# A change to a kernel

A Trainium2 kernel in raw Bass. Each change is traced through the code before it is run; then its result is given, and at the end why.

## The inputs

From the reference program:

~~~python
kernel_name = 'mk_xattn_seq_d4_seqx_r8_eb9bf3'
~~~

The reference program's inputs, by name, type and shape:

~~~text
x: float32 [8, 100, 256]
ctx_1024: float32 [8, 1444, 128]
pos_1xS: int32 [1, 100]
mask_BxS2_bk0: bool [8, 1444]
mask_BxS_ik0: int32 [8, 100]
L0_xattn_ln_q_g: float32 [256]
L0_xattn_ln_q_b: float32 [256]
L0_xattn_Wq: float32 [256, 1024]
L0_xattn_Wkv: float32 [128, 2048]
L0_xattn_Wo: float32 [1024, 256]
L0_xattn_attn_gate: float32 [1]
L0_xattn_ln_ff_g: float32 [256]
L0_xattn_ln_ff_b: float32 [256]
L0_xattn_W1: float32 [256, 1024]
L0_xattn_W2: float32 [1024, 256]
L0_xattn_ff_gate: float32 [1]
L1_xattn_ln_in_w: float32 [256]
L1_xattn_ln_post_attn_w: float32 [256]
L1_xattn_ln_post_cross_w: float32 [256]
L1_xattn_v_qkv: float32 [256, 768]
L1_xattn_l_qkv: float32 [256, 768]
L1_xattn_v_dense: float32 [256, 256]
L1_xattn_l_dense: float32 [256, 256]
L1_xattn_cq_w: float32 [256, 128]
L1_xattn_ckv_w: float32 [128, 256]
L1_xattn_cdense_w: float32 [128, 256]
L1_xattn_v_gate: float32 [256, 688]
L1_xattn_v_up: float32 [256, 688]
L1_xattn_v_down: float32 [688, 256]
L1_xattn_l_gate: float32 [256, 688]
L1_xattn_l_up: float32 [256, 688]
L1_xattn_l_down: float32 [688, 256]
L2_xattn_W_mem: float32 [256, 128]
L2_xattn_W_gate: float32 [256, 512]
L2_xattn_b_gate: float32 [256]
L2_xattn_norm_w: float32 [256]
L3_xattn_W_mem: float32 [256, 128]
L3_xattn_W_gate: float32 [256, 512]
L3_xattn_b_gate: float32 [256]
L3_xattn_norm_w: float32 [256]
~~~

## The kernel

This version passes the check below. Parts that the changes do not touch are left out, as marked.

~~~python
import numpy as np
import concourse.bass as bass
from concourse import mybir
from contextlib import ExitStack
FP32 = mybir.dt.float32
FP32R = mybir.dt.float32r
U8 = mybir.dt.uint8
I32 = mybir.dt.int32
ALU = mybir.AluOpType
ACT = mybir.ActivationFunctionType
AX = mybir.AxisListType
P = 128
B, S, D = 8, 100, 256
T = B * S
HALF = T // 2
C = D // P
# ... lines 17 to 22 left out
FC1 = -(-FF1 // P)
BIG = 3.0e38
FMAX = 3.4e38
CHUNKS = 12
# ... lines 27 to 34 left out
WIDE = dict(groups=[[128] * 4, [128] * 3, [128] * 3, [128, 128, 64]],
            q_pieces=[(0, 3), (3, 6), (6, 8), (8, 11), (11, 14), (14, 16)],
            tiles=[[c] for c in range(CHUNKS)], ring=3, item_slots=[(0, 8)] * 4, t_slot=3, n_slot=3, bias_slot=6, c_slot=3, rb_slot=8,
            exp_lag=1, rden_slot=1)
NARROW = dict(groups=[[S]], q_pieces=[(0, 1)],
              tiles=[[0, 1, 2, 3], [4, 5, 6, 7], [8, 9], [10, 11]], ring=2, c_slot=1, rb_slot=3,
# ... lines 41 to 46 left out
def batch_counts(a):
    nu = sum(len(g) for g in a["groups"])
    ng, nt, nq = len(a["groups"]), len(a["tiles"]), len(a["q_pieces"])
# ... lines 50 to 61 left out
def build_layers(nc, ins, out):
    ctx = ExitStack()
    with ctx:
# ... lines 65 to 89 left out
        vm = sb("vm", [P, T])
        cossin = sb("cossin", [P, 2, S])
        late = sb("late", [P, SK // 4 + 7])
        tgate = sb("tgate", [P, 2])
# ... lines 94 to 96 left out
        ps = ctx.enter_context(nc.psum_tensor("ps", [P, 8, 512], FP32))
        pthi, ptlo = pt[:, :, 0, :], pt[:, :, 1, :]
        ones = ones_r[:, :].bitcast(FP32)
# ... lines 100 to 111 left out
        xe = work[:, 1536:4736].rearrange("p (e c t) -> p e c t", e=2, c=C)
        xn = work[:, 4736:6336].rearrange("p (c t) -> p c t", c=C)
        xc = work[:, 1536:3136].rearrange("p (c t) -> p c t", c=C)
        rstd = work[:, 7136:7936]
        rmask = work[:, 6336:7136].rearrange("p (e t) -> p e t", e=2)
# ... lines 117 to 119 left out
        wo = wflat[:, 0:2048].rearrange("p (c n) -> p c n", c=8)
        w1 = wflat[:, 2048:4096].rearrange("p (c n) -> p c n", c=C)
        w2 = wflat[:, 4096:6144].rearrange("p (c n) -> p c n", c=8)
# ... lines 123 to 128 left out
        wdown = wflat[:, 5504:8576].rearrange("p (e c n) -> p e c n", e=2, c=FC1)
        gsilu = wflat[:, 8576:9376].rearrange("p (j t) -> p j t", j=2)
        hgu = wflat[:, 9376:9776]
        wcd = wflat[:, 9776:10032]
# ... lines 133 to 140 left out
        big8 = big[:, :].rearrange("p (c t) -> p c t", c=8)
# ... lines 142 to 146 left out
        cT = big[:, T:2 * T]
        qbd1 = big[:, 4 * T:6 * T]
        hexp = big[:, 0:12 * HALF].rearrange("p (e c t) -> p e c t", e=2, c=FC1)
        mc = big[:, 0:2 * T].rearrange("p (c t) -> p c t", c=C)
        gate = big[:, 2 * T:4 * T].rearrange("p (c t) -> p c t", c=C)
        ctxT = xn
# ... lines 153 to 160 left out
        VEC = {n: k for k, n in enumerate(
            ["ln_q_g", "ln_q_b", "ln_ff_g", "ln_ff_b", "ln_in", "ln_cross", "ln_post", "n2", "n3", "b2", "b3"])}
        def raw_ctx(l):
            return raw if len(ATTS[l]["groups"]) > 1 else raw_narrow
        def vcol(name, c):
            return vec[:, 2 * VEC[name] + c:2 * VEC[name] + c + 1]
        A = {n: sem(n) for names in STARTED_BY.values() for n in names}
        passed = {n: sem(f"passed_{n}") for n in ("loads", "scores")}
        load_consts = sem("load_consts")
        load_x = [sem("load_x_first"), sem("load_x_second")]
# ... lines 171 to 181 left out
        consts = sem("consts")
        mean_mm = sem("mean_mm")
        centred = sem("centred")
        squared = sem("squared")
        var_mm = sem("var_mm")
        std_ok = sem("std_ok")
        norm_step = sem("norm_step")
        norm_ok = sem("norm_ok")
        gates_ok = sem("gates_ok")
        DENSE = ["q0", "o0", "f1", "f2", "qk", "rt", "vt", "d1", "cq", "cd", "gu", "dn", "g2", "g3"]
        mm = {n: sem(f"{n}_mm") for n in DENSE}
        ev = {n: sem(f"{n}_ev") for n in DENSE}
        rt_s = sem("rt_s")
        xe_v = sem("xe_v")
        xe_l = sem("xe_l")
        gu_h = sem("gu_h")
        gu_silu = sem("gu_silu")
# ... lines 199 to 228 left out
        def wait(eng, l, name, i, j, k=0):
# ... lines 230 to 236 left out
        def plan(a, k, nxt, after_next=False):
# ... lines 238 to 249 left out
            return [(first + m * slots // n, it) for m, it in enumerate(items)]
# ... lines 251 to 266 left out
        def _(sp):
            for n in STARTED_BY["sync"]:
                sp.sem_inc(A[n], LEAD)
            for t in range(2):
                sp.dma_start(x[:, :, t * HALF:(t + 1) * HALF], ins["xT"][:, :, t * HALF:(t + 1) * HALF])\
                  .then_inc(load_x[t], 16)
            for dst, src in [(vec[:, :], ins["vec"]), (ident[:, :], ins["ident"]),
                             (hmask8[:, :], ins["hmask8"]), (hmask16[:, :], ins["hmask16"]),
                             (tgate[:, :], ins["gates"].partition_broadcast(P)),
                             (postab, ins["postab"]), (pos_i, ins["pos"].partition_broadcast(P)),
                             (tt_i, ins["tt"].partition_broadcast(P))]:
                sp.dma_start(dst, src).then_inc(load_consts, 16)
# ... lines 279 to 281 left out
            def attention_loads(l, ready=None, first=False):
# ... lines 283 to 288 left out
                def load_queries(i, j):
                    b = sp.snap(i * 2 + j)
                    ready(i, j)
# ... lines 292 to 296 left out
                    if l == 0:
                        sp.dma_start(qb[:, j, :].rearrange("p (c t) -> p c t", c=8),
                                     big8[:, :, bass.ds(b * S, S)]).then_inc(A["q_in"], 16)
# ... lines 300 to 340 left out
            sp.wait_ge(consts, 2)
            attention_loads(0, lambda i, j: sp.wait_ge(ev["q0"], 16))
            sp.wait_ge(A["t_mm"], done(0, "t_mm"))
            sp.dma_start(wo, ins["wo"]).then_inc(load_wo, 16)
            sp.dma_start(w1, ins["w1"]).then_inc(load_w12, 16)
            sp.dma_start(w2, ins["w2"]).then_inc(load_w12, 16)
# ... lines 347 to 355 left out
            sp.wait_ge(mm["o0"], 4)
# ... lines 357 to 362 left out
            sp.dma_start(wcd, ins["wcd"]).then_inc(load_cd, 16)
            for g in range(2):
                for e in range(2):
                    sp.dma_start(wgu[:, g, e, :, :], ins["gu"][g, e]).then_inc(load_gu, 16)
            for e in range(2):
                sp.dma_start(wdown[:, e, 0:FC1 - 1, :], ins["down"][e, 0:(FC1 - 1) * P, :]
                             .rearrange("(c p) n -> p c n", p=P)).then_inc(load_down, 16)
                sp.dma_start(wdown[0:FF1 % P, e, FC1 - 1, :], ins["down"][e, (FC1 - 1) * P:FF1, :])\
                  .then_inc(load_down, 16)
            for l in (2, 3):
                if l == 2:
                    sp.wait_ge(mm["cd"], 4)
                else:
                    sp.wait_ge(mm["g2"], 4)
# ... lines 377 to 379 left out
                def ready(i, j):
                    of_first = isinstance(i, int) and (i, j) == (0, 0)
                    if l == 2:
                        sp.wait_ge(ev["dn"], 2 if of_first else 4)
                    else:
                        sp.wait_ge(norm_ok, 14 if of_first else 16)
                attention_loads(l, ready)
                if l == 2:
                    attention_loads(3, first=True)
            for t in range(2):
                sp.wait_ge(norm_ok, 16 + 2 * t + 2)
                sp.dma_start(out[:, :, t * HALF:(t + 1) * HALF], x[:, :, t * HALF:(t + 1) * HALF]).then_inc(stored, 16)
            sp.wait_ge(stored, 32)
        @block.tensor
        def _(pe):
            for n in STARTED_BY["tensor"]:
                pe.sem_inc(A[n], LEAD)
            pe.sem_inc(sa_ctt, LEAD)
            pe.sem_inc(sa_s, LEAD)
            pe.sem_inc(sa_c, LEAD)
            def bank(t, m):
# ... lines 401 to 428 stand in the diff
                            last = pe.matmul(bank(t, m)[0:rows, :], w, v, start=n == 0, stop=n == len(ops) - 1)
                        last.then_inc(mm[name], 1)
            def gate_chunk(l, t, m):
                for n in range(4):
                    last = pe.matmul(bank(t, m), wgate[:, n, m * P:(m + 1) * P],
                                     half((x if n < 2 else mc)[:, n % 2, :], t), start=n == 0, stop=n == 3)
                last.then_inc(mm[f"g{l}"], 1)
            def attention(l):
                a = ATTS[l]
                groups, tiles, ring = a["groups"], a["tiles"], a["ring"]
                nu = sum(len(g) for g in groups)
                nq, nt, ngr = len(a["q_pieces"]), len(tiles), len(groups)
                def q_piece(i, j, xq):
                    p = j % 2
# ... lines 443 to 451 left out
                    dst = ps[:, xq % 3, :]
                    if l == 0:
                        h0, h1 = a["q_pieces"][xq]
                        for n in range(h0, h1):
                            h = head_at(n)
                            r = DH0 * (h % 2)
                            last = pe.matmul(dst[:, (n - h0) * S:(n - h0 + 1) * S], wk0[r:r + DH0, h // 2, :],
                                             qb[r:r + DH0, p, (h // 2) * S:(h // 2 + 1) * S], start=True, stop=True)
                    elif l == 1:
                        last = pe.matmul(dst[:, 0:c1 - c0], wck, qbd1[:, c0:c1], start=True, stop=True)
                    else:
                        for c in range(C):
                            last = pe.matmul(dst[:, 0:S], wmem[:, c, :], qb[:, p, c * S:(c + 1) * S],
                                             start=c == 0, stop=c == C - 1)
                    last.then_inc(A["q_mm"], 1)
                def s_piece(i, j, g, u, jj):
# ... lines 468 to 483 left out
                    dst = ps[0:m, jj, 0:k1 - k0]
                    for r, (w, v) in enumerate([(qhi, thi), (qhi, tlo), (qlo, thi)]):
                        last = pe.matmul(dst, w[:, p, col:col + m], v[:, p, k0:k1], start=r == 0, stop=r == 2)
                    last.then_inc(A["s_mm"], 1)
                def t_tile(i, j, k, c):
# ... lines 489 to 492 left out
                    dst = ps[:, 3 + tt % ring, :]
                    off = 0
                    for ch in tiles[c]:
                        kr, ks = chunk_rows(ch), chunk_start(ch)
                        for u, rows in enumerate(groups[k]):
                            src = wide[0:rows, slot_of(a, k, u, j), ks:ks + kr]
                            last = pe.transpose(dst[0:kr, off:off + rows], src, ident[0:rows, 0:rows])
                            off += rows
                    last.then_inc(A["t_mm"], 1)
                def pv_tile(i, j, k, c):
# ... lines 503 to 509 left out
                    for n, ch in enumerate(tiles[c]):
                        kr = chunk_rows(ch)
                        if ngr == 1:
                            cols = slice(n * w, (n + 1) * w)
                            products = [(2 * w, nhi, pt[0:kr, tt % ring, :, cols]), (w, nlo, pthi[0:kr, tt % ring, cols])]
                            for r, (cw, lh, rh) in enumerate(products if ch == 0 else products[::-1]):
                                last = pe.matmul(ps[:, 6, 0:cw], lh[0:kr, p, ch, :], rh,
                                                 start=ch == 0 and r == 0, stop=ch == CHUNKS - 1 and r == 1)
                            continue
                        for r, (lh, rh) in enumerate([(nhi, pthi), (nhi, ptlo), (nlo, pthi)]):
# ... lines 520 to 523 left out
                def rb(i, j, k):
# ... lines 525 to 530 left out
                    for u, rows in enumerate(groups[k]):
                        for r, d in enumerate((diag_hi, diag_lo)):
# ... lines 533 to 562 left out
                def step(i, j, k, nxt, before=None, after_next=False):
                    last = k == ngr - 1
                    items = plan(a, k, nxt, after_next)
                    for s in range(nt + 2):
# ... lines 567 to 573 left out
                        if before is not None and s - a["c_slot"] in range(a["c_pieces"]):
# ... lines 575 to 591 left out
                    with pe.Fori(0, B // 2 - 1) as i:
                        for j in range(2):
                            for k in range(1, ngr):
                                step(i, j, k, True)
                            step(i, j + 1, 0, True, before=(i, j))
                    for j in range(2):
                        for k in range(1, ngr):
                            step(B // 2 - 1, j, k, j == 0)
                        if j == 0:
                            step(B // 2 - 1, 1, 0, False, before=(B // 2 - 1, 0))
                else:
                    with pe.Fori(0, B // 2 - 2) as i:
                        for j in range(2):
                            step(i, j + 1, 0, True, before=(i, j), after_next=True)
                    for b in (B - 3, B - 2, B - 1):
# ... lines 607 to 613 stand in the diff
                    pe.wait_ge(load_w0, 48)
            dense("q0", 8, lambda t, m: [(wq[:, c, m * P:(m + 1) * P], half(xn[:, c, :], t)) for c in range(C)], ready)
            pe.wait_ge(ev["q0"], 16)
            pe.wait_ge(pos_ok, 5)
            for n in range(2):
                last = pe.matmul(ps[:, 7, n * S:(n + 1) * S], postab[:, n * P:(n + 1) * P], onehot, start=True, stop=True)
            last.then_inc(cossin_mm, 1)
            attention(0)
# ... lines 622 to 637 stand in the diff
                pe.wait_ge(xe_l, t + 1)
                pe.wait_ge(load_qkv, 48)
            dense("qk", 4, lambda t, m: experts(wqkv, t, m), ready)
            def ready(t):
                pe.wait_ge(ev["qk"], 4 * t + 4)
                pe.wait_ge(load_rot, 32)
            dense("rt", 4, lambda t, m: [(rot, half(qk[:, m, :], t))], ready)
            for b in range(B):
                pe.wait_ge(rt_s, b + 1)
                for n in range(4):
                    e, c = n // 2, n % 2
                    last = pe.matmul(ps[0:S, b, 0:D], xe[:, e, c, b * S:(b + 1) * S], wqkv[:, e, c, 2 * D:3 * D],
                                     start=n == 0, stop=n == 3)
                last.then_inc(mm["vt"], 1)
# ... lines 652 to 680 left out
            pe.wait_ge(ev["vt"], 8)
# ... lines 682 to 685 left out
            with pe.Fori(0, B // 2 - 1) as i:
                for j in (1, 2):
                    sa_scores(i, j + 1)
                    sa_transposes(i, j)
                    sa_turn(i, j - 1)
                    sa_values(i, j)
            sa_transposes(B // 2 - 1, 1)
            sa_turn(B // 2 - 1, 0)
            sa_values(B // 2 - 1, 1)
            for t in range(2):
                if t == 0:
                    pe.wait_ge(load_d1, 32)
                    pe.wait_ge(sa_m, LEAD + 4 * B)
                else:
# ... lines 700 to 710 stand in the diff
            pe.wait_ge(ev["cq"], 2)
            pe.wait_ge(wcv_ok, 1)
            pe.wait_ge(load_w1att, 32)
            attention(1)
# ... lines 715 to 722 stand in the diff
                pe.wait_ge(xe_l, 4 + t + 1)
                for m in range(FC1):
                    rows = min(P, FF1 - m * P)
                    if m >= 2:
                        pe.wait_ge(gu_h, t * FC1 + m - 1)
                    for g in range(2):
                        for n in range(4):
                            e, c = n // 2, n % 2
                            last = pe.matmul(ps[0:rows, 4 * t + (2 * m + g) % 4, 0:HALF],
                                             wgu[:, g, e, c, m * P:m * P + rows], half(xe[:, e, c, :], t),
                                             start=n == 0, stop=n == 3)
# ... lines 734 to 743 stand in the diff
                    last.then_inc(mm["dn"], 1)
            for l in (2, 3):
                pe.wait_ge(load_w23, 48 * (l - 1))
                if l == 2:
                    pe.wait_ge(ev["dn"], 4)
                else:
                    pe.wait_ge(norm_ok, 14)
                attention(l)
# ... lines 752 to 758 stand in the diff
                act.sem_inc(A[n], LEAD)
            act.sem_inc(sa_e, LEAD)
            act.sem_inc(sa_pt, LEAD)
            act.sem_inc(sa_out, LEAD)
            def bank(t, m):
                return ps[:, 4 * t + m % 4, 0:HALF]
            def tok(ap, t):
                return ap[:, :, t * HALF:(t + 1) * HALF]
            def norm(n, centre, eps):
                table(ACT.Sqrt)
                for t in range(2):
                    if centre:
                        act.wait_ge(centred, 2 * n + t + 1)
                        src = xc
                    else:
# ... lines 774 to 780 stand in the diff
                       .then_inc(std_ok, 1)
            def table(func):
                act.activation(warm[:, 0:1], eps5[:, 0:1], func)
            def x_ready(n, t):
                if n == 2:
                    act.wait_ge(ev["f2"], 2 * t + 2)
                elif n == 3:
                    act.wait_ge(ev["d1"], 2 * t + 2)
                elif n == 4:
                    act.wait_ge(ev["cd"], 2 * t + 2)
                else:
                    act.wait_ge(fuse, 4 * (n - 5) + 2 * t + 2)
            def attention(l):
                a = ATTS[l]
                groups, tiles, ring = a["groups"], a["tiles"], a["ring"]
                nt, ngr = len(tiles), len(groups)
                scale = 1.0 if l < 2 else D ** -0.5
# ... lines 798 to 808 left out
                def pt_hi(i, j, k, c):
                    tt = k * nt + c
                    kr = chunk_rows(tiles[c][0])
                    w = sum(groups[k]) * len(tiles[c])
# ... lines 813 to 821 left out
                def c_out(i, j, xq):
                    b = i * 2 + j
                    wait(act, l, "c_mm", i, j, xq + 1)
                    if l == 0:
                        dst, w = big8[:, 4 * xq:4 * xq + 4, bass.ds(b * S, S)], 4
                    elif l == 1:
                        dst, w = cT[:, bass.ds(b * S, S)].unsqueeze(1), 1
                    else:
                        dst, w = mc[:, :, bass.ds(b * S, S)], 2
                    act.activation(dst, ps[:, 7, 0:w * S].rearrange("p (c t) -> p c t", c=w), ACT.Copy)\
                       .then_inc(A["c_ev"], 1)
                def step(i, j, k, nxt, before=None, after_next=False):
# ... lines 834 to 836 left out
                    for s in range(nt + 2):
# ... lines 838 to 845 left out
                        if before is not None and s - a["c_slot"] in range(a["c_pieces"]):
# ... lines 847 to 875 left out
            act.wait_ge(consts, 1)
            norm(0, True, eps5)
            act.wait_ge(consts, 3)
            for t in range(2):
                for m in range(8):
                    act.wait_ge(mm["q0"], 8 * t + m + 1)
                    act.activation(big8[:, m, t * HALF:(t + 1) * HALF], bank(t, m), ACT.Copy, scale=DH0 ** -0.5)\
                       .then_inc(ev["q0"], 1)
            act.wait_ge(load_consts, 16 * 8)
            act.activation(tgate[:, :], tgate[:, :], ACT.Tanh).then_inc(gates_ok, 1)
# ... lines 886 to 889 left out
            norm(1, True, eps5)
            for t in range(2):
                for m in range(8):
                    act.wait_ge(mm["f1"], 8 * t + m + 1)
                    act.activation(big8[:, m, t * HALF:(t + 1) * HALF], bank(t, m), ACT.Gelu).then_inc(ev["f1"], 1)
            norm(2, False, eps6)
            for t in range(2):
                for m in range(4):
                    act.wait_ge(mm["qk"], 4 * t + m + 1)
                    act.activation(qk[:, m, t * HALF:(t + 1) * HALF], bank(t, m), ACT.Copy,
                                   scale=HD1 ** -0.5 if m < C else 1.0).then_inc(ev["qk"], 1)
            for b in range(B):
                act.wait_ge(mm["vt"], b + 1)
                act.activation(vtok[:, b, :], ps[0:S, b, 0:D], ACT.Copy).then_inc(ev["vt"], 1)
# ... lines 904 to 928 left out
            norm(3, False, eps6)
            for t in range(2):
                act.wait_ge(mm["cq"], t + 1)
                act.activation(cq[:, t * HALF:(t + 1) * HALF], bank(t, 0), ACT.Copy, scale=float(np.float32(CHD1 ** -0.5)))\
                   .then_inc(ev["cq"], 1)
            attention(1)
            norm(4, False, eps6)
            for t in range(2):
                for m in range(FC1):
                    rows = min(P, FF1 - m * P)
                    act.wait_ge(mm["gu"], 2 * (t * FC1 + m) + 1)
                    if t * FC1 + m >= 2:
                        act.wait_ge(gu_h, t * FC1 + m - 1)
                    act.activation(gsilu[0:rows, m % 2, :], ps[0:rows, 4 * t + (2 * m) % 4, 0:HALF], ACT.Silu)\
                       .then_inc(gu_silu, 1)
            for l in (2, 3):
                attention(l)
                name = f"g{l}"
                for t in range(2):
                    for m in range(C):
                        act.wait_ge(mm[name], 2 * t + m + 1)
                        act.activation(gate[:, m, t * HALF:(t + 1) * HALF], bank(t, m), ACT.Sigmoid,
                                       bias=vcol(f"b{l}", m)).then_inc(ev[name], 1)
                norm(l + 3, False, eps6)
        @block.vector
        def _(dve):
            for n in STARTED_BY["vector"]:
                dve.sem_inc(A[n], LEAD)
            for s_ in (sa_m, sa_x, sa_sub, sa_den, sa_ct):
                dve.sem_inc(s_, LEAD)
            steps = [0]
            def chain(ins):
                steps[0] += 1
                ins.then_inc(norm_step, 1)
                dve.wait_ge(norm_step, steps[0])
            def bank(t, m):
                return ps[:, 4 * t + m % 4, 0:HALF]
            def tok(ap, t):
                return ap[:, :, t * HALF:(t + 1) * HALF]
            def both(ap):
# ... lines 969 to 1014 stand in the diff
                nu = sum(len(g) for g in groups)
                nt, ngr = len(tiles), len(groups)
                scale = 1.0 if l < 2 else D ** -0.5
                def t_hi(i, j):
                    wait(dve, l, "s_mm", i, j - 1, 0)
                    wait(dve, l, "raw_t", i, j, 16)
                    dve.tensor_copy(thi[:, j % 2, :], raw[:, 0:SK]).then_inc(A["t_hi"], 1)
                def n_hi(i, j):
                    wait(dve, l, "pv_mm", i, j - 1, 0)
                    wait(dve, l, "raw_n", i, j, 32)
                    dve.tensor_copy(nhi[:, j % 2, :, :], raw_ctx(l).rearrange("p (c d) -> p c d", c=CHUNKS)).then_inc(A["n_hi"], 1)
                def t_lo(i, j):
                    wait(dve, l, "t_hi", i, j, 1)
                    dve.tensor_tensor(tlo[:, j % 2, :], raw[:, 0:SK], thi[:, j % 2, :].bitcast(FP32), ALU.subtract)\
                       .then_inc(A["t_lo"], 1)
                def make_bias(i, j):
                    if l == 0:
                        wait(dve, l, "raw_m", i, j, 16)
                        dve.tensor_scalar(bias[:, j % 2, :], mask_u8, BIG, -BIG, ALU.mult, ALU.add)\
                           .then_inc(A["bias"], 1)
                def q_lo(i, j, xq):
                    c0, c1 = q_cols(a, xq)
                    wait(dve, l, "q_hi", i, j, xq + 1)
                    dve.scalar_tensor_tensor(qlo[:, j % 2, c0:c1], ps[:, xq % 3, 0:c1 - c0], scale,
                                             qhi[:, j % 2, c0:c1].bitcast(FP32), ALU.mult, ALU.subtract)\
                       .then_inc(A["q_lo"], 1)
                def s_neg(i, j, g, u, jj):
# ... lines 1042 to 1053 left out
                    dve.tensor_tensor_reduce(out=wide[0:m, s, k0:k1], in0=ps[0:m, jj, 0:k1 - k0],
                                             in1=bias[0:m, j % 2 if l == 0 else 0, k0:k1], scale=-1.0, scalar=FMAX,
                                             op0=ALU.add, op1=ALU.min, accum_out=negmin3[0:m, s, jj:jj + 1])\
# ... lines 1057 to 1062 left out
                def rden(i, j, g, part):
# ... lines 1064 to 1066 left out
                    if part == 0:
                        wait(dve, l, "p_exp", i, j, unit_index(a, g, len(groups[g]) - 1) + 1)
                        ins_ = dve.reciprocal(rdn[0:m, s:e], den[0:m, s:e])
# ... lines 1070 to 1072 left out
                    else:
                        wait(dve, l, "rden", i, j, 3 * g + 2)
                        ins_ = dve.tensor_tensor(rdn_lo[0:m, s:e], rdn[0:m, s:e], rdn_hi[0:m, s:e].bitcast(FP32),
                                                 ALU.subtract)
                    ins_.then_inc(A["rden"], 1)
                def pt_lo(i, j, k, c):
                    tt = k * nt + c
                    kr = chunk_rows(tiles[c][0])
                    w = sum(groups[k]) * len(tiles[c])
                    wait(dve, l, "pt_hi", i, j, tt + 1)
                    dve.tensor_tensor(ptlo[0:kr, tt % ring, 0:w], ps[0:kr, 3 + tt % ring, 0:w],
                                      pthi[0:kr, tt % ring, 0:w].bitcast(FP32), ALU.subtract).then_inc(A["pt_lo"], 1)
                def o_ev(i, j, k):
# ... lines 1086 to 1090 left out
                    if ngr > 1:
                        wait(dve, l, "rb_sb", i, j, k + 1)
                        dve.tensor_tensor(outT[:, c0:c0 + w], ps[:, 6, 0:w], rbc[:, 0:w], ALU.mult)\
# ... lines 1094 to 1097 left out
                    dve.tensor_tensor(both_parts, ps[:, 6, 0:2 * w].rearrange("p (r q) -> p r q", r=2),
                                      rbc[:, 0:w].unsqueeze(1).to_broadcast([P, 2, w]), ALU.mult).then_inc(A["o_ev"], 1)
                    wait(dve, l, "o_ev", i, j, 1)
                    dve.tensor_tensor(outT[:, 0:w], both_parts[:, 0, :], both_parts[:, 1, :], ALU.add)\
# ... lines 1102 to 1143 left out
                    q_lo(0, 0, xq)
                for u in range(len(groups[0])):
                    for jj in range(3):
                        s_neg(0, 0, 0, u, jj)
                    nmax(0, 0, 0, u)
                n_hi(0, 0)
                if ngr == 1:
                    q_lo(0, 1, 0)
                    t_hi(0, 1)
                    t_lo(0, 1)
                with dve.Fori(0, B // 2 - 1) as i:
                    for j in range(2):
                        for k in range(ngr):
                            step(i, j, k, True, True)
# ... lines 1158 to 1170 stand in the diff
                    n = 4 * t + m
                    q4 = qk[:, m, t * HALF:(t + 1) * HALF].rearrange("p (b s) -> p b s", s=S)
                    r4 = rotated[:, n % 2, :].rearrange("p (b s) -> p b s", s=S)
                    cos4 = cossin[:, 0, :].unsqueeze(1).to_broadcast([P, 4, S])
                    sin4 = cossin[:, 1, :].unsqueeze(1).to_broadcast([P, 4, S])
                    dve.wait_ge(mm["rt"], n + 1)
                    if n >= 2:
                        dve.wait_ge(rope, 2 * (n - 1))
                    dve.tensor_tensor(r4, bank(t, m).rearrange("p (b s) -> p b s", s=S), sin4, ALU.mult).then_inc(rt_s, 1)
                    dve.tensor_tensor(q4, q4, cos4, ALU.mult).then_inc(rope, 1)
                    dve.wait_ge(rope, 2 * n + 1)
                    dve.wait_ge(rt_s, n + 1)
                    dve.tensor_tensor(q4, q4, r4, ALU.add).then_inc(rope, 1)
            def sa_soft(i, j):
                s_ = sself[:, j % 2, :, :]
                smax = rstat[:, j % 2, 0:HEADS]
                for n in range(4):
# ... lines 1188 to 1190 left out
                    dve.tensor_tensor(s_[:, 4 * n:4 * n + 4, :],
                                      ps[0:S, n, 0:4 * S].rearrange("p (h q) -> p h q", h=4),
                                      causal.unsqueeze(1).to_broadcast([S, 4, S]), ALU.add).then_inc(sa_m, 1)
# ... lines 1194 to 1196 left out
                dve.tensor_tensor(s_, s_, smax.unsqueeze(2).to_broadcast([S, HEADS, S]), ALU.subtract).then_inc(sa_sub, 1)
            def sa_norm(i, j):
                ssum, srec = rstat[:, j % 2, HEADS:2 * HEADS], rstat[:, j % 2, 2 * HEADS:3 * HEADS]
                dve.wait_ge(sa_e, i * 2 + (LEAD + j + 1))
                dve.tensor_reduce(ssum, sself[:, j % 2, :, :], AX.X, ALU.add).then_inc(sa_den, 1)
                dve.wait_ge(sa_den, i * 4 + (LEAD + 2 * j + 1))
                dve.reciprocal(srec, ssum).then_inc(sa_den, 1)
# ... lines 1204 to 1206 left out
                dve.tensor_tensor(ctok.rearrange("p (h d) -> p h d", h=HEADS),
                                  ps[0:S, 6, 0:D].rearrange("p (h d) -> p h d", h=HEADS),
                                  srec.unsqueeze(2).to_broadcast([S, HEADS, HD1]), ALU.mult).then_inc(sa_ct, 1)
            sa_soft(0, 0)
            with dve.Fori(0, B // 2 - 1) as i:
                for j in range(2):
                    sa_soft(i, j + 1)
                    sa_norm(i, j)
            sa_soft(B // 2 - 1, 1)
            for t in range(2):
                if t == 1:
                    sa_norm(B // 2 - 1, 0)
                    sa_norm(B // 2 - 1, 1)
                dve.wait_ge(sa_out, LEAD + 4 * t + 4)
# ... lines 1221 to 1231 stand in the diff
                    n = t * FC1 + m
                    rows = min(P, FF1 - m * P)
                    dve.wait_ge(mm["gu"], 2 * n + 2)
                    dve.wait_ge(gu_silu, n + 1)
                    if n >= 1:
                        dve.wait_ge(ev["gu"], n)
                    dve.tensor_tensor(hgu[0:rows, :], ps[0:rows, 4 * t + (2 * m + 1) % 4, 0:HALF],
                                      gsilu[0:rows, m % 2, :], ALU.mult).then_inc(gu_h, 1)
                for m in range(C):
                    dve.wait_ge(mm["dn"], 2 * t + m + 1)
                    xs = x[:, m, t * HALF:(t + 1) * HALF]
                    dve.tensor_tensor(xs, bank(t, m), xs, ALU.add).then_inc(ev["dn"], 1)
            for l in (2, 3):
                attention(l)
                if l == 2:
                    attention(3, first=True)
                name = f"g{l}"
                for t in range(2):
                    for m in range(C):
                        dve.wait_ge(ev[name], 2 * t + m + 1)
                        gs = gate[:, m, t * HALF:(t + 1) * HALF]
                        xs = x[:, m, t * HALF:(t + 1) * HALF]
                        chain(dve.tensor_tensor(gs, gs, mc[:, m, t * HALF:(t + 1) * HALF], ALU.mult))
# ... lines 1255 to 1261 stand in the diff
                pool.sem_inc(A[n], LEAD)
            pool.sem_inc(sa_kbd, LEAD)
            pool.memset(eps5[:, :], 1e-5)
            pool.memset(eps6[:, :], 1e-6)
            pool.memset(ones, 1.0).then_inc(consts, 1)
            pool.memset(raw, 0.0)
            for q in (qhi, qlo):
                pool.memset(q[:, :, HEADS * S:].bitcast(FP32), 0.0)
            pool.memset(vm[:, :], 0.0).then_inc(consts, 1)
            pool.wait_ge(load_consts, 16 * 8)
            pool.tensor_copy(pos_f, pos_i).then_inc(pos_ok, 1)
            pool.wait_ge(pos_ok, 1)
            pool.tensor_scalar(pos_neg, pos_f, 0.0, float(S), ALU.is_lt, ALU.mult).then_inc(pos_ok, 1)
            pool.wait_ge(pos_ok, 2)
            pool.tensor_tensor(pos_f, pos_f, pos_neg, ALU.add).then_inc(pos_ok, 1)
# ... lines 1277 to 1282 left out
            pool.tensor_tensor(vm[:, :].rearrange("p (b s) -> p b s", b=B)[:, :, 0:S - 1],
                               tt_one[:, :, 0:S - 1], tt_one[:, :, 1:S], ALU.mult).then_inc(consts, 1)
            def tok(ap, t):
                return ap[:, :, t * HALF:(t + 1) * HALF]
            def attention(l, first=False):
# ... lines 1288 to 1290 left out
                def t_lo(i, j):
                    wait(pool, l, "t_hi", i, j, 1)
                    pool.tensor_tensor(tlo[:, j % 2, :], raw[:, 0:SK], thi[:, j % 2, :].bitcast(FP32), ALU.subtract)\
                        .then_inc(A["t_lo"], 1)
                def n_lo(i, j):
                    wait(pool, l, "n_hi", i, j, 1)
                    pool.tensor_tensor(nlo[:, j % 2, :, :], raw_ctx(l).rearrange("p (c d) -> p c d", c=CHUNKS),
                                       nhi[:, j % 2, :, :].bitcast(FP32), ALU.subtract).then_inc(A["n_lo"], 1)
                def make_qbd(i, j):
                    if l == 1:
                        wait(pool, l, "q_mm", i, j, 0)
                        pool.tensor_tensor(qbd1.rearrange("p (h q) -> p h q", h=HEADS),
                                           cq[:, bass.ds((i * 2 + j) * S, S)].unsqueeze(1).to_broadcast([P, HEADS, S]),
                                           hmask16[:, :].unsqueeze(2).to_broadcast([P, HEADS, S]), ALU.mult)\
                            .then_inc(A["qbd"], 1)
                def make_diag(i, j, g):
# ... lines 1307 to 1312 left out
                    pool.tensor_tensor(diag_hi[0:m, 0:nu, 0:m], eye, rdn_hi[0:m, s:s + nu].bitcast(FP32)
                                       .unsqueeze(2).to_broadcast([m, nu, m]), ALU.mult)
                    pool.tensor_tensor(diag_lo[0:m, 0:nu, 0:m], eye, rdn_lo[0:m, s:s + nu]
                                       .unsqueeze(2).to_broadcast([m, nu, m]), ALU.mult).then_inc(A["diag"], 1)
# ... lines 1317 to 1342 left out
            def make_kbd(i, j):
# ... lines 1344 to 1346 left out
                for c in range(C):
                    ins_ = pool.tensor_tensor(kbd[:, j, 8 * c:8 * c + 8, :],
                                              qk[:, 2 + c, now].unsqueeze(1).to_broadcast([P, 8, S]),
                                              hmask8[:, :].unsqueeze(2).to_broadcast([P, 8, S]), ALU.mult)
# ... lines 1351 to 1355 left out
            for t in range(2):
                pool.wait_ge(xe_v, 2 + t + 1)
                pool.tensor_tensor(tok(xe[:, 1, :, :], t), tok(ctxT, t), tok(xe[:, 0, :, :], t), ALU.subtract)\
                    .then_inc(xe_l, 1)
# ... lines 1360 to 1365 left out
            pool.wait_ge(ev["cq"], 2)
            attention(1)
            for t in range(2):
                if t == 1:
                    pool.wait_ge(mm["dn"], 2)
                for m in range(FC1):
                    n = t * FC1 + m
                    rows = min(P, FF1 - m * P)
                    pool.wait_ge(gu_h, n + 1)
                    pool.tensor_tensor(hexp[0:rows, 0, m, :], hgu[0:rows, :], vm[0:rows, t * HALF:(t + 1) * HALF],
                                       ALU.mult).then_inc(gu_v, 1)
                    pool.wait_ge(gu_v, n + 1)
                    pool.tensor_tensor(hexp[0:rows, 1, m, :], hgu[0:rows, :], hexp[0:rows, 0, m, :],
                                       ALU.subtract).then_inc(ev["gu"], 1)
            for l in (2, 3):
                if l == 2:
                    pool.wait_ge(mm["gu"], 4 * FC1)
                else:
                    pool.wait_ge(norm_ok, 16)
# ... lines 1385 to 1390 left out
def _constants():
# ... lines 1392 to 1398 left out
    return dict(
# ... lines 1400 to 1402 left out
        causal=np.where(np.tril(np.ones((S, S), bool)), f(0), f(-BIG)).astype(f))
def kernel(**inputs):
# ... lines 1405 to 1411 left out
    vec = [g0("ln_q_g"), g0("ln_q_b"), g0("ln_ff_g"), g0("ln_ff_b"), g1("ln_in_w"), g1("ln_post_cross_w"),
           g1("ln_post_attn_w"), g["L2_xattn_norm_w"], g["L3_xattn_norm_w"], g["L2_xattn_b_gate"], g["L3_xattn_b_gate"]]
    f = np.float32
    arrays = dict(
        xT=g["x"].reshape(T, D).T.reshape(C, P, T).transpose(1, 0, 2), ctx=ctx, ctxT=ctx.transpose(0, 2, 1),
# ... lines 1417 to 1419 left out
        wq=_chunks(g0("Wq")), wk0=_chunks(wkv[:, :F0].T), wv0=wkv[:, F0:], wo=_chunks(g0("Wo")),
        w1=_chunks(g0("W1")), w2=_chunks(g0("W2")),
        qkv=np.stack([_chunks(g1("v_qkv")), _chunks(g1("l_qkv"))]),
        dense1=np.stack([_chunks(g1("v_dense")), _chunks(g1("l_dense"))]),
        wcq=_chunks(g1("cq_w")), wck=ckv[:, :DM].T, wcv=ckv[:, DM:], wcd=g1("cdense_w"),
        gu=np.stack([np.stack([_chunks(g1(e + k)) for e in ("v_", "l_")]) for k in ("gate", "up")]),
# ... lines 1426 to 1439 left out
    return y.transpose(2, 1, 0).reshape(B, S, D)
~~~

## The check

Each version is built for the chip and then run in the instruction-level simulator with its race detector on. The run must end, and the outputs must be finite and agree with the reference within bounds. A version can fail by a data race, a semaphore race, a deadlock, NaN or inf, wrong values, a read of memory that it has not written, or a refusal by the build. The simulator fills memory that was never written with NaN and refuses most reads of bytes that still belong to an earlier tile.

## Change 1, to the kernel above

~~~diff
--- before.py
+++ after.py
@@ -401,28 +401,28 @@
                 return ps[:, 4 * t + m % 4, 0:HALF]
             def half(ap, t):
                 return ap[:, t * HALF:(t + 1) * HALF]
-            def norm(n, centre):
-                if centre:
-                    for t in range(2):
-                        if n == 0:
-                            pe.wait_ge(load_x[t], 16)
-                            pe.wait_ge(consts, 1)
-                        else:
-                            pe.wait_ge(ev["o0"], 2 * t + 2)
-                        for c in range(C):
-                            last = pe.matmul(bank(t, 0), ones, half(x[:, c, :], t), start=c == 0, stop=c == C - 1)
-                        last.then_inc(mean_mm, 1)
-                for t in range(2):
-                    pe.wait_ge(squared, 2 * n + t + 1)
-                    for c in range(C):
-                        last = pe.matmul(bank(t, 1), ones, half(xn[:, c, :], t), start=c == 0, stop=c == C - 1)
-                    last.then_inc(var_mm, 1)
-            def dense(name, tiles, operands, ready):
+            def mean(n, t):
+                if n == 0:
+                    pe.wait_ge(load_x[t], 16)
+                    pe.wait_ge(consts, 1)
+                else:
+                    pe.wait_ge(ev["o0"], 2 * t + 2)
+                for c in range(C):
+                    last = pe.matmul(bank(t, 0), ones, half(x[:, c, :], t), start=c == 0, stop=c == C - 1)
+                last.then_inc(mean_mm, 1)
+            def var(n, t):
+                pe.wait_ge(squared, 2 * n + t + 1)
+                for c in range(C):
+                    last = pe.matmul(bank(t, 1), ones, half(xn[:, c, :], t), start=c == 0, stop=c == C - 1)
+                last.then_inc(var_mm, 1)
+            def dense(name, tiles, operands, ready, between=None):
                 for t in range(2):
                     ready(t)
                     for m in range(tiles):
                         if m >= 4:
                             pe.wait_ge(ev[name], t * tiles + m - 3)
+                        if t == 1 and between:
+                            between(m)
                         ops = operands(t, m)
                         rows = ops[0][0].shape[1]
                         for n, (w, v) in enumerate(ops):
@@ -607,7 +607,10 @@
                         step(b // 2, b % 2, 0, b < B - 1, before=((b - 1) // 2, (b - 1) % 2), after_next=b < B - 2)
                 for xq in range(a["c_pieces"]):
                     c_piece(B // 2 - 1, 1, xq)
-            norm(0, True)
+            for t in range(2):
+                mean(0, t)
+            for t in range(2):
+                var(0, t)
             def ready(t):
                 pe.wait_ge(norm_ok, 2 * t + 2)
                 if t == 0:
@@ -622,16 +625,19 @@
             def ready(t):
                 pe.wait_ge(A["c_ev"], done(0, "c_ev"))
                 pe.wait_ge(load_wo, 16)
-            dense("o0", 2, lambda t, m: [(wo[:, c, m * P:(m + 1) * P], half(big8[:, c, :], t)) for c in range(8)], ready)
-            norm(1, True)
+            dense("o0", 2, lambda t, m: [(wo[:, c, m * P:(m + 1) * P], half(big8[:, c, :], t)) for c in range(8)], ready,
+                  lambda m: mean(1, 0) if m == 0 else var(1, 0))
+            mean(1, 1)
+            var(1, 1)
             def ready(t):
                 pe.wait_ge(norm_ok, 4 + 2 * t + 2)
                 pe.wait_ge(load_w12, 32)
             dense("f1", 8, lambda t, m: [(w1[:, c, m * P:(m + 1) * P], half(xn[:, c, :], t)) for c in range(C)], ready)
             def ready(t):
                 pe.wait_ge(ev["f1"], 8 * t + 8)
-            dense("f2", 2, lambda t, m: [(w2[:, c, m * P:(m + 1) * P], half(big8[:, c, :], t)) for c in range(8)], ready)
-            norm(2, False)
+            dense("f2", 2, lambda t, m: [(w2[:, c, m * P:(m + 1) * P], half(big8[:, c, :], t)) for c in range(8)], ready,
+                  lambda m: var(2, 0) if m == 1 else None)
+            var(2, 1)
             def experts(w, t, m, n=P):
                 return [(w[:, e, c, m * P:m * P + n], half(xe[:, e, c, :], t)) for e in range(2) for c in range(C)]
             def ready(t):
@@ -700,11 +706,13 @@
                     sa_turn(B // 2 - 1, 1)
                 pe.wait_ge(xe_l, 2 + t + 1)
                 for m in range(C):
+                    if t == 1 and m == 1:
+                        var(3, 0)
                     ops = experts(wdn1, t, m)
                     for n, (w, v) in enumerate(ops):
                         last = pe.matmul(bank(t, m), w, v, start=n == 0, stop=n == len(ops) - 1)
                     last.then_inc(mm["d1"], 1)
-            norm(3, False)
+            var(3, 1)
             def ready(t):
                 pe.wait_ge(norm_ok, 8 + 2 * t + 2)
             dense("cq", 1, lambda t, m: [(wcq[:, c, :], half(xn[:, c, :], t)) for c in range(C)], ready)
@@ -715,8 +723,9 @@
             def ready(t):
                 pe.wait_ge(A["c_ev"], done(1, "c_ev"))
                 pe.wait_ge(load_cd, 16)
-            dense("cd", 2, lambda t, m: [(wcd[:, m * P:(m + 1) * P], half(cT, t))], ready)
-            norm(4, False)
+            dense("cd", 2, lambda t, m: [(wcd[:, m * P:(m + 1) * P], half(cT, t))], ready,
+                  lambda m: var(4, 0) if m == 1 else None)
+            var(4, 1)
             for t in range(2):
                 if t == 0:
                     pe.wait_ge(load_gu, 64)
@@ -734,10 +743,11 @@
                         last.then_inc(mm["gu"], 1)
                 if t == 0:
                     pe.wait_ge(load_down, 64)
-                pe.wait_ge(ev["gu"], t * FC1 + FC1)
                 for m in range(C):
                     for n in range(2 * FC1):
-                        e, c = n // FC1, n % FC1
+                        e, c = n % 2, n // 2
+                        if m == 0 and e == 0:
+                            pe.wait_ge(ev["gu"], t * FC1 + c + 1)
                         rows = min(P, FF1 - c * P)
                         last = pe.matmul(bank(t, m), wdown[0:rows, e, c, m * P:(m + 1) * P], hexp[0:rows, e, c, :],
                                          start=n == 0, stop=n == 2 * FC1 - 1)
@@ -752,7 +762,8 @@
                 pe.wait_ge(A["c_ev"], done(l, "c_ev"))
                 for m in range(C):
                     gate_chunk(l, 1, m)
-                norm(l + 3, False)
+                for t in range(2):
+                    var(l + 3, t)
         @block.scalar
         def _(act):
             for n in STARTED_BY["scalar"]:
@@ -774,7 +785,6 @@
                         x_ready(n, t)
                         src = x
                     act.activation(tok(xn, t), tok(src, t), ACT.Square).then_inc(squared, 1)
-                for t in range(2):
                     act.wait_ge(var_mm, 2 * n + t + 1)
                     act.activation(rstd[:, t * HALF:(t + 1) * HALF], bank(t, 1), ACT.Sqrt, bias=eps[:, 0:1],
                                    scale=1.0 / D)\
@@ -969,46 +979,51 @@
                 return ap.unsqueeze(1).to_broadcast([P, C, HALF])
             def half(ap, c, t):
                 return ap[:, c, t * HALF:(t + 1) * HALF]
-            def norm(n, centre, g, bvec, dst=xn, experts=False):
-                if centre:
-                    for t in range(2):
-                        dve.wait_ge(mean_mm, 2 * n + t + 1)
-                        dve.scalar_tensor_tensor(tok(xc, t), both(bank(t, 0)), -1.0 / D, tok(x, t), ALU.mult, ALU.add)\
-                           .then_inc(centred, 1)
-                src = xc if centre else x
-                if n == 0:
-                    dve.wait_ge(load_consts, 16 * 8)
-                for t in range(2):
-                    r = rstd[:, t * HALF:(t + 1) * HALF]
-                    dve.wait_ge(std_ok, 2 * n + t + 1)
-                    chain(dve.reciprocal(r, r))
-                    if experts:
-                        rv, rl = rmask[:, 0, :], rmask[:, 1, :]
-                        chain(dve.tensor_tensor(rv, r, vm[:, t * HALF:(t + 1) * HALF], ALU.mult))
-                        chain(dve.tensor_tensor(rl, r, rv, ALU.subtract))
-                        for e, re in enumerate((rv, rl)):
-                            for c in range(C):
-                                last = dve.scalar_tensor_tensor(xe[:, e, c, t * HALF:(t + 1) * HALF], half(src, c, t),
-                                                                vcol(g, c), re, ALU.mult, ALU.mult)
-                            last.then_inc((xe_v, xe_l)[e], 1)
-                        continue
-                    for c in range(C):
-                        d = half(dst, c, t)
-                        last = dve.scalar_tensor_tensor(d, half(src, c, t), vcol(g, c), r, ALU.mult, ALU.mult)
-                        if bvec is not None:
-                            chain(last)
-                            last = dve.tensor_scalar(d, d, vcol(bvec, c), None, ALU.add)
-                        last.then_inc(norm_ok, 1)
-            def residual(name, gcol=None):
-                for t in range(2):
-                    for m in range(C):
-                        dve.wait_ge(mm[name], 2 * t + m + 1)
-                        xs = x[:, m, t * HALF:(t + 1) * HALF]
-                        if gcol is None:
-                            dve.tensor_tensor(xs, bank(t, m), xs, ALU.add).then_inc(ev[name], 1)
-                        else:
-                            dve.scalar_tensor_tensor(xs, bank(t, m), tgate[:, gcol:gcol + 1], xs, ALU.mult, ALU.add)\
-                               .then_inc(ev[name], 1)
+            def centre(n, t):
+                dve.wait_ge(mean_mm, 2 * n + t + 1)
+                dve.scalar_tensor_tensor(tok(xc, t), both(bank(t, 0)), -1.0 / D, tok(x, t), ALU.mult, ALU.add)\
+                   .then_inc(centred, 1)
+            def norm(n, t, g, bvec=None, src=x, dst=xn, experts=False):
+                r = rstd[:, t * HALF:(t + 1) * HALF]
+                dve.wait_ge(std_ok, 2 * n + t + 1)
+                chain(dve.reciprocal(r, r))
+                if experts:
+                    rv, rl = rmask[:, 0, :], rmask[:, 1, :]
+                    chain(dve.tensor_tensor(rv, r, vm[:, t * HALF:(t + 1) * HALF], ALU.mult))
+                    chain(dve.tensor_tensor(rl, r, rv, ALU.subtract))
+                    for e, re in enumerate((rv, rl)):
+                        for c in range(C):
+                            last = dve.scalar_tensor_tensor(xe[:, e, c, t * HALF:(t + 1) * HALF], half(src, c, t),
+                                                            vcol(g, c), re, ALU.mult, ALU.mult)
+                        last.then_inc((xe_v, xe_l)[e], 1)
+                    return
+                for c in range(C):
+                    d = half(dst, c, t)
+                    last = dve.scalar_tensor_tensor(d, half(src, c, t), vcol(g, c), r, ALU.mult, ALU.mult)
+                    if bvec is not None:
+                        chain(last)
+                        last = dve.tensor_scalar(d, d, vcol(bvec, c), None, ALU.add)
+                    last.then_inc(norm_ok, 1)
+            def residual(name, t, m, gcol=None):
+                dve.wait_ge(mm[name], 2 * t + m + 1)
+                xs = x[:, m, t * HALF:(t + 1) * HALF]
+                if gcol is None:
+                    dve.tensor_tensor(xs, bank(t, m), xs, ALU.add).then_inc(ev[name], 1)
+                else:
+                    dve.scalar_tensor_tensor(xs, bank(t, m), tgate[:, gcol:gcol + 1], xs, ALU.mult, ALU.add)\
+                       .then_inc(ev[name], 1)
+            def residual_norm(name, n, *norm_args, gcol=None, **norm_kwargs):
+                centred_too = norm_kwargs.get("src") is xc
+                for m in range(C):
+                    residual(name, 0, m, gcol)
+                if centred_too:
+                    centre(n, 0)
+                residual(name, 1, 0, gcol)
+                norm(n, 0, *norm_args, **norm_kwargs)
+                residual(name, 1, 1, gcol)
+                if centred_too:
+                    centre(n, 1)
+                norm(n, 1, *norm_args, **norm_kwargs)
             def attention(l, first=False):
                 a = ATTS[l]
                 groups, tiles, ring = a["groups"], a["tiles"], a["ring"]
@@ -1158,13 +1173,15 @@
                 for j in range(2):
                     for k in range(ngr):
                         step(B // 2 - 1, j, k, j == 0)
-            norm(0, True, "ln_q_g", "ln_q_b")
+            for t in range(2):
+                centre(0, t)
+            dve.wait_ge(load_consts, 16 * 8)
+            for t in range(2):
+                norm(0, t, "ln_q_g", "ln_q_b", src=xc)
             attention(0)
             dve.wait_ge(gates_ok, 1)
-            residual("o0", 0)
-            norm(1, True, "ln_ff_g", "ln_ff_b")
-            residual("f2", 1)
-            norm(2, False, "ln_in", None, experts=True)
+            residual_norm("o0", 1, "ln_ff_g", "ln_ff_b", gcol=0, src=xc)
+            residual_norm("f2", 2, "ln_in", gcol=1, experts=True)
             dve.wait_ge(cossin_ok, 1)
             for t in range(2):
                 for m in range(4):
@@ -1221,11 +1238,9 @@
                 dve.tensor_tensor(tok(xe[:, 0, :, :], t), tok(ctxT, t), both(vm[:, t * HALF:(t + 1) * HALF]), ALU.mult)\
                    .then_inc(xe_v, 1)
             attention(1, first=True)
-            residual("d1")
-            norm(3, False, "ln_cross", None)
+            residual_norm("d1", 3, "ln_cross")
             attention(1)
-            residual("cd")
-            norm(4, False, "ln_post", None, experts=True)
+            residual_norm("cd", 4, "ln_post", experts=True)
             attention(2, first=True)
             for t in range(2):
                 for m in range(FC1):
@@ -1255,7 +1270,8 @@
                         if m == 0:
                             dve.wait_ge(mm[name], 2 * t + 2)
                         dve.tensor_tensor(xs, xs, gs, ALU.add).then_inc(fuse, 1)
-                norm(l + 3, False, f"n{l}", None, dst=x)
+                for t in range(2):
+                    norm(l + 3, t, f"n{l}", dst=x)
         @block.gpsimd
         def _(pool):
             for n in STARTED_BY["gpsimd"]:
~~~

### Trace

1. Hunks in order.
- PE norm is split into `mean(n, t)` (bank 4t, `mean_mm`) and `var(n, t)` (bank 4t+1, `var_mm`). `dense` gains `between`, called for t = 1.
- Norm 0 is unrolled with `mean` twice, then `var` twice.
- o0 gets `mean(1,0)` and `var(1,0)` in between, then `mean(1,1)`, `var(1,1)`. f2 gets `var(2,0)`.
- d1 gets `var(3,0)` before its last tile, and cd gets `var(4,0)`.
- The dn loop interleaves e and c, and the single `ev["gu"]` wait becomes one per c.
- Norms 5 and 6 loop over `var`.
- ACT: Square and Sqrt share one t loop.
- DVE: `centre`, per-half `norm`, per-tile `residual` and `residual_norm`. They touch xc, xn, xe, rmask, rstd, x, `centred`, `norm_ok`, `xe_v`, `xe_l` and `ev`.

2. Norm 0, counts. PE runs mean 1, mean 2, then waits `squared` 1. DVE runs both centres before any norm. ACT takes `centred` 1, Square, then waits `var_mm` 1, which PE supplies without needing `squared` 2. Sqrt gives `std_ok` 1. The second trip repeats this with 2. DVE waits for `load_consts` before using `vcol`. No cycle forms.

3. o0 and norm 1. Does the interleaving deadlock? PE issues o0 t=0 (mm 1, 2; banks 0, 1). `mean(1,0)` waits `ev["o0"]` 2, supplied by the two DVE residuals, then writes bank 0 and raises `mean_mm` to 3. PE does tile (1,0) in bank 4, mm 3. `var(1,0)` waits `squared` 3: DVE's `centre(1,0)` needs `mean_mm` 3, and ACT's Square needs `centred` 3. Both are met. DVE then takes `residual(1,0)` at mm 3 and `norm(1,0)` at `std_ok` 3, supplied through `var_mm` 3. PE produces mm 4, `residual(1,1)` follows, ev reaches 4, and `mean(1,1)` supplies `centre(1,1)`. All waits close.

4. Banks and data for the same place. Bank 1 takes `var(1,0)` only after ev 2, so DVE's residual has left it. Bank 4 is rewritten by `mean(1,1)` after ev 4, and bank 5 after `squared` 4, which follows ev 4. The x half read by `centre(1,0)` was finished before `mean_mm` 3, through PE's ev wait. Half 0 of xn is overwritten by the norm after `std_ok` 3, which follows PE's `var_mm` 3. f1 waits `norm_ok` 6 and 8, so banks 0–3 and 4–7 are free of ACT and DVE reads.

5. f2 and norm 2. `var(2,0)` waits `squared` 5, which ACT issues after `ev["f2"]` 2; ACT has all f1 Gelus behind it, and PE's t = 1 `ready` needs them too. The Square writes half 0 of xn, whose f1 readers finished before f2 produced anything. xe half 0 is written while the last f2 tile reads big8 and w2. These are views of big and wflat, while xe is a view of work. Other aliases of work are in left-out lines. The single rmask pair is reused by t = 1 on the same in-order DVE after a chained reciprocal, so those reads precede the rewrite.

6. d1 and norm 3. PE has passed `xe_l` 4 and issued mm 3 before `var(3,0)` waits `squared` 7. ACT reaches norm 3 after its self-attention outputs, which precede `xe_v` 4 anyway. Square for half 0 overwrites the ctxT alias, and both its readers for half 0 precede `xe_l` 3, hence d1 t=0. Half 1 needs ev 4, after `xe_l` 4. This closes on `pe.wait_ge(xe_l, 2 + t + 1)`.

7. cd and norm 4. The shape is as in step 5: `squared` 9 after `ev["cd"]` 2, var in banks 1 and 5. The gu product starts after `xe_l` 5, past the Sqrt read of bank 1. It closes. The `residual_norm` arguments bind: "ln_ff_b" lands in `bvec`, and `src=xc` passes the same object tested with `is xc`.

8. Norms 5 and 6. ACT's Square of half 1 may now coincide with DVE's norm writing half 0 of x, but the columns are disjoint. PE's `var` needs only `squared`, in order. `norm_ok` totals are unchanged.

9. dn: is the operand wait enough? FC1 follows from `wdown` width 3072 = 2·FC1·256, so FC1 = 6. hexp with `12 * HALF` agrees. For c = 0 the wait is `ev["gu"]` ≥ 1, and hexp chunk 0 for both e is written by then. At c = 5 the wait is ≥ 6. Operands are covered, with start at n = 0 and stop at n = 11. The m = 1 pass has all six behind it.

10. dn: is the destination bank free? gu chunk m at t = 0 uses banks (2m)%4 and (2m+1)%4: chunk 0 uses 0 and 1, chunk 3 uses 2 and 3, chunk 4 uses 0 and 1, chunk 5 uses 2 and 3. The dn tile m = 0 goes to `bank(t, 0)`, bank 0. The removed line `pe.wait_ge(ev["gu"], t * FC1 + FC1)` meant that chunk 4 had passed ACT, DVE and Pool before bank 0 was rewritten.

11. What orders it now? Before chunk 4 PE waits `gu_h` ≥ 3, and before chunk 5 `gu_h` ≥ 4, which covers chunks 0–3 only. Then come `load_down` 64 and `ev["gu"]` ≥ 1. None implies `gu_silu` 5. ACT's Silu of chunk 4 reads `ps[0:rows, 4 * t + (2 * m) % 4, 0:HALF]`, bank 0, after `mm["gu"]` ≥ 9. PE's dn matmul with `start=True` writes bank 0 with no wait on that read. The waits for c = 1, 2, 3 ask only 2, 3, 4. The first wait that implies the Silu is c = 4 (`ev["gu"]` ≥ 5), eight matmuls too late.

12. At t = 1 the same holds in bank 4: the last bank wait is `gu_h` ≥ 10, the dn wait is `ev["gu"]` ≥ 7, and Silu of chunk 4 raises `gu_silu` to 11. The Trainium skill's PSUM page says the chip does not arbitrate between engines on one bank and quadrant, and that the access must be semaphore-guarded by bank. Bank 1 is safe, since dn's m = 1 comes after `ev["gu"]` ≥ 6.

13. Weighing. Everything up to norm 4 closes on its counts. The dn accumulation writes bank 0 unordered with ACT's read of chunk 4 on every schedule, even where the timing happens to keep them apart. Wrong values would be only a consequence. The forecast is a data race on PSUM bank 0 in the down projection.

Verdict before the run: it fails with a data race (chance of passing: 6 in 100).

### Result

The version failed with a data race.

~~~text
PsumBankConflict: PSUM bank conflict (core 0): PE WRITE(ps) and the earlier Activation READ(ps) both use PSUM bank 0, partitions 0-31, and nothing orders them: the earlier instruction is Activation instruction #1290 and engine PE is only synchronized with Activation instructions through #1289.
Prior Instruction I-11137 : ACT Activation wait:S[gu_h]>=3 out=[dt.float32@wide_set+8576:[[10108, 128], [1, 400]]] in=[dt.float32@ps_set:[[4096, 128], [1, 400]], 0, 1, 0] func=ActivationFunctionType.Silu  update:S[gu_silu]++1
Current Instruction I-7403 :  PE Matmult wait:S[gu_ev]>=1 out=[dt.float32@ps_set:[[4096, 128], [1, 400]]] in=[dt.float32@big_set:[[6400, 128], [1, 400]], dt.float32@wide_set+5504:[[10108, 128], [1, 128]]] start_tensor_calc=True stop_tensor_calc=False tile_size=(128, 128) tile_position=(0, 0) 
~~~

## Trying a fix

Step 11 found it: Activation #1290, `gu_h` >= 3, is the Silu of chunk 4 (m - 1 = 3), and PE's `gu_ev` >= 1 does not cover it. PE must wait `gu_h` >= t * FC1 + FC1 - 1, since `gu_h` follows `gu_silu`; this leaves the per-chunk waits.

~~~diff
--- before.py
+++ after.py
@@ -744,4 +744,5 @@
                 if t == 0:
                     pe.wait_ge(load_down, 64)
+                pe.wait_ge(gu_h, t * FC1 + FC1 - 1)
                 for m in range(C):
                     for n in range(2 * FC1):
~~~

The waits become `gu_h` >= 5 and 11, so chunk 4's readers have left banks 0 and 1, or 4 and 5. Chunk 5 reads the other two banks and may still run. DVE needs `mm["gu"]`, `gu_silu` and earlier `ev["gu"]` counts to get there, and DVE and Pool need `mm["dn"]` 2 from the previous half, so no cycle forms. What remains is a later fault in norms 5 and 6 or in a left-out line, which looks unlikely. Chance of passing: 92 in 100.

The patched version passed the check.

The pass confirms that the added wait closes the bank conflict in the simulator; the patched version was not run on a chip. It cures the fault and keeps the per-chunk waits. It gives up overlap of the first down-projection matmuls with chunk 4's Silu and product. "PE must wait `gu_h`" is too strong: `gu_silu` at the same count covers the Silu, and `ev["gu"]` covers the second bank.

## Why change 1 failed

The rule that decides the case is in the Trainium skill's PSUM page: the chip neither arbitrates nor stalls two engines on one bank and quadrant, so an overlap raises an error and spoils the read. Before the change, the wait for all FC1 chunks of `ev["gu"]` also proved that the PSUM reads were over. A matmul landing first would overwrite gate values. A chip is exposed; whether its timing meets the overlap is not run.

The trace in hindsight. The forecast before the run was right, and step 11 decided it. The message does not print PE's `gu_h` ≥ 4; that count comes from the code. Step 5 left some aliases of `work` to omitted lines, and step 6 used ACT's place after self-attention, also largely omitted. The patched version keeps the norm and residual interleaving and passed, which settles those doubts for the simulator only. Step 12's t = 1 case, bank 4 with waits 10 and 7, recounts correctly; the message stops at t = 0, and the added wait of 11 covers it.

To carry over. When one wait for a whole group is split into waits per chunk, list every hazard that the old wait closed, including reads of the PSUM bank about to be rewritten, and check that for each of them some wait or other ordering still stands before the access that it protects. One wait need not cover them all: here bank 0 needs it before the first matmul of `m = 0`, bank 1 only before the first of `m = 1`.
